# Attention, quantized feed-forward, Mamba and LoRA layers over eight sequences

A Trainium2 kernel in raw Bass, and a series of changes to it. Each change is traced through the code, then its result is given.

The kernel takes eight sequences of 256 × 128 through attention with extra line features, a block-quantized gated feed-forward, a Mamba scan and a LoRA feed-forward. On each engine `run` makes turns: turn `k` advances generators such as `prep` for sequence k + 2, `core` for k + 1 and the later stages for k and k - 1, and each generator yields a time key before its next group of instructions. The first and last turns are unrolled and the middle ones are one `Fori` loop. Matmul results go to the PSUM tensors `fr` and `bk` and are copied or reduced into SBUF by the scalar and vector engines, while the sync engine loads inputs and sends split bf16 values through `stack_dram` and `max_dram` into `stack`. Counted semaphores order the engines and the DMAs, and `Chain` objects serve dependent instructions of one engine.

## The inputs

The reference program's inputs, by name, type and shape:

~~~text
L0_attn_x: float32 [8, 256, 128]
L0_attn_qkv_w: float32 [128, 384]
L0_attn_qkv_b: float32 [384]
L0_attn_w1_write: float32 [128, 64]
L0_attn_w2_write: float32 [128, 64]
L0_attn_w1_read: float32 [128, 64]
L0_attn_w2_read: float32 [128, 64]
L0_attn_geo_w: float32 [128, 128]
L0_attn_geo_b: float32 [128]
L0_attn_gate_w: float32 [128, 16]
L0_attn_gate_b: float32 [16]
L0_attn_inc_scale: float32 [16]
L0_attn_out_w: float32 [128, 128]
L0_attn_out_b: float32 [128]
L0_ffn_w_gate: float32 [352, 128]
L0_ffn_w_up: float32 [352, 128]
L0_ffn_w_down: float32 [128, 352]
L1_attn_rms_w: float32 [128]
L1_attn_in_W: float32 [128, 512]
L1_attn_in_b: float32 [512]
L1_attn_conv_w: float32 [256, 4]
L1_attn_conv_b: float32 [256]
L1_attn_A_log: float32 [256, 16]
L1_attn_dbc_W: float32 [256, 48]
L1_attn_dbc_b: float32 [48]
L1_attn_dup_W: float32 [16, 256]
L1_attn_dup_b: float32 [256]
L1_attn_out_W: float32 [256, 128]
L1_attn_out_b: float32 [128]
L1_ffn_W1: float32 [512, 128]
L1_ffn_b1: float32 [512]
L1_ffn_W2: float32 [128, 512]
L1_ffn_b2: float32 [128]
L1_ffn_scale: float32 []
~~~

## The kernel

This version passes the check below. Parts that the changes do not touch are left out, as marked.

~~~python
import concourse.bass as bass
from concourse import mybir
from contextlib import ExitStack
F32 = mybir.dt.float32
BF16 = mybir.dt.bfloat16
I32 = mybir.dt.int32
ALU = mybir.AluOpType
ACT = mybir.ActivationFunctionType
AX = mybir.AxisListType
P = 128
BATCH, T, D = 8, 256, 128
TT = T // P
H, DH = 16, 8
NTERM = 9
KROWS = NTERM * DH
MROWS = 2
FF, BLK = 352, 16
FCH = [(0, 128), (128, 128), (256, 96)]
DI, N, KC, DTR = 256, 16, 4, 16
NC = DI // P
H1 = 512
RC = H1 // P
LR = 4
BIG = 1.0e30
ROUND = 1.5 * 2.0 ** 22
EXPONENT = 0x7F800000
T_S, U_S = 0.0, 1.25
T_ST, U_ST = 31.0, 1.75
T_NORM = 0.0
T_PREP = 3.0
T_END = 0.0
T_FFN, T_MAMBA, T_SCAN = 18.0, 45.0, 67.0
U_SCAN = 3.9
T_LORA = 32.0
LN_SHIFT = 20
class Chain:
    def __init__(self, eng, sem):
        self.eng, self.sem, self.count = eng, sem, 0
    def __call__(self, ins):
        self.count += 1
        ins.then_inc(self.sem, 1)
# ... lines 42 to 51 left out
def build(nc, x, qkv_w, qkv_b, w1_write, w2_write, w1_read, w2_read, geo_w, geo_b, gate_w, gate_b,
# ... lines 53 to 55 left out
    with ctx:
        def sb(name, shape, dt=F32):
            return ctx.enter_context(nc.sbuf_tensor(name, shape, dt))
        def sem(name):
            return ctx.enter_context(nc.semaphore(name))
# ... lines 61 to 137 left out
        combT = sb("combT", [P, T])
        zz = [sb(f"z{i}", [P, TT, D]) for i in range(3)]
        bn6 = [sb(f"bn6_{i}", [P, TT, 6]) for i in range(3)]
        mv = [sb(f"mv{i}", [P, TT, 2]) for i in range(3)]
        lnv = [sb(f"lnv{i}", [P, TT]) for i in range(3)]
        rstd = [sb(f"rstd{i}", [P, TT]) for i in range(3)]
        x1 = sb("x1", [P, TT, D])
        qamax = sb("qamax", [P, 80])
        qscale = sb("qscale", [P, 80])
        qrec = sb("qrec", [P, 80])
        qinv = sb("qinv", [P, 80])
        xq = sb("xq", [P, TT, D])
        xqT = sb("xqT", [P, T])
# ... lines 151 to 167 left out
        QO = 3 * TT * FF + 3 * T
        qn, qe = (shared[:, QO + i * (6 * D + FF):QO + (i + 1) * (6 * D + FF)] for i in range(2))
        CO, SO = 16 * T, 20 * T
        conv = shared[:, CO:CO + 4 * T].rearrange("p (k c t) -> p k c t", k=2, c=NC)
        dpre, dexp, drelu = (shared[:, o:o + NC * T].rearrange("p (c t) -> p c t", c=NC) for o in (SO, SO + NC * T, 8 * T))
        LO = (2 * LR + 1) * D
# ... lines 174 to 183 left out
        fr = ctx.enter_context(nc.psum_tensor("fr", [P, 4, 512], F32))
        bk = ctx.enter_context(nc.psum_tensor("bk", [P, 4, 512], F32))
        stack_dram = nc.dram_tensor("stack_dram", (4, 3, P, T), BF16, kind="Internal").ap()
        max_dram = nc.dram_tensor("max_dram", (2, MROWS, H, T), BF16, kind="Internal").ap()
        s_w = sem("weights_loaded")
        s_pool0, s_dve0, s_act0, s_pe0 = (sem(n) for n in ("pool_setup", "dve_setup", "act_setup", "pe_setup"))
        dve_chain, act_chain, pool_chain = sem("dve_chain"), sem("act_chain"), sem("pool_chain")
        x_loaded = sem("x_loaded")
        xT_ps, xT_sb = sem("xT_ps"), sem("xT_sb")
        qk_ps, vg_ps, lin_ps = sem("qk_ps"), sem("vg_ps"), sem("lin_ps")
        lin_sb, vals_qk = sem("lin_sb"), sem("vals_qk")
        gate_pre, gate_exp, v_sb = sem("gate_pre"), sem("gate_exp"), sem("v_sb")
        lin_sq, lin_ss, lin_rn, lin_n = (sem(n) for n in ("lin_sq", "lin_ss", "lin_rn", "lin_n"))
        xb_loaded, xb_sb, vraw_sb, cstd_sb = sem("xb_loaded"), sem("xb_sb"), sem("vraw_sb"), sem("cstd_sb")
        geoT_ps, vals_all = sem("geoT_ps"), sem("vals_all")
        hi_sb, rest1_sb, mid_sb, lo_sb = (sem(n) for n in ("hi_sb", "rest1_sb", "mid_sb", "lo_sb"))
        stack_w = sem("stack_w")
        stack_r = [sem("stack_qk_r"), sem("stack_lines_r")]
        s_ps, s_max = sem("s_ps"), sem("s_max")
        mx_sb = sem("mx_sb")
        mT_ps, m_sb, m_w = sem("mT_ps"), sem("m_sb"), sem("m_w")
        m_r = [sem("m_qk_r"), sem("m_lines_r")]
        st_ps, p_exp, p_mask, pv_ps = (sem(n) for n in ("st_ps", "p_exp", "p_mask", "pv_ps"))
        att_sb, attT_ps = sem("att_sb"), sem("attT_ps")
        comb_sb, combT_ps, combT_sb, ao_ps = (sem(n) for n in ("comb_sb", "combT_ps", "combT_sb", "ao_ps"))
        ln_mv = [sem("att_ln_mv"), sem("ln_mv"), sem("lora_ln_mv")]
        ln_rs = [sem("att_ln_rs"), sem("ln_rs"), sem("lora_ln_rs")]
        x1_sb, x1_read = sem("x1_sb"), sem("x1_read")
# ... lines 212 to 251 left out
        ALL_W = 16 * len(loads)
        def run(eng, chain, streams):
            def turn(k):
                if chain:
                    chain.restart()
                interleave([stream(k + ahead) for stream, ahead in streams
                            if not isinstance(k, int) or 0 <= k + ahead < BATCH])
            for k in range(-2, 1):
                turn(k)
            with eng.Fori(1, BATCH - 2) as k:
                turn(k)
            for k in range(BATCH - 2, BATCH + 1):
                turn(k)
        FIRST_STEPS = [(j, T_SCAN + j * U_SCAN) for j in range(4)]
        LAST_STEPS = [(j, T_END + (j - 4) * U_SCAN) for j in range(4, 8)]
        def is_first(b):
            return isinstance(b, int) and b == 0
        def heads(e):
            return [8 * (e // 2) + 2 * c + e % 2 for c in range(4)]
        @block.sync
        def _(sp):
            sp.wait_ge(s_pool0, 1)
            for dst, src in loads:
                sp.dma_start(dst, src, allow_slow_non_contiguous=True).then_inc(s_w, 16)
            def prep(f):
                yield T_PREP - 2
                if not is_first(f):
                    sp.wait_ge(xT_ps, f)
                sp.dma_start(x_tm[:], x[f].rearrange("(t p) n -> p t n", p=P)).then_inc(x_loaded, 16)
                for i, ready in enumerate((hi_sb, mid_sb, lo_sb)):
                    yield T_PREP + (19, 23.5, 26)[i]
                    sp.wait_ge(ready, f + 1)
                    sp.dma_start(stack_dram[:, i].rearrange("t p n -> p t n"), parts[:, i]).then_inc(stack_w, 16)
                for a in range(2):
                    yield T_ST + (12 * (a + 1) + 1) * U_ST
                    if a == 0:
                        sp.wait_ge(stack_w, f * 48 + 48)
                    if not is_first(f):
                        sp.wait_ge(st_ps, f * 24 - 12 + 12 * a)
                    for i in range(3):
                        rows = slice(i * 3 * DH, (i + 1) * 3 * DH)
                        sp.dma_start(stack[rows, 2 + a].rearrange("p h n -> p (h n)"),
                                     stack_dram[2 + a].rearrange("i (d h) n -> (i d) (h n)", d=DH)).then_inc(stack_r[a], 16)
                        for j in range(3):
                            rows = slice((3 * i + j) * DH, (3 * i + j + 1) * DH)
                            sp.dma_start(stack[rows, a].rearrange("p h n -> p (h n)"),
                                         stack_dram[a, i].rearrange("(d h) n -> d (h n)", d=DH)).then_inc(stack_r[a], 16)
            def core(f):
                for a in range(2):
                    yield T_S + 12 * (a + 1) * U_S + 2
                    sp.wait_ge(m_sb, f * 2 + a + 1)
                    sp.dma_start(max_dram[a].rearrange("i h n -> h i n"), mparts[:, a]).then_inc(m_w, 16)
                    yield T_S + 12 * (a + 1) * U_S + 4
                    sp.wait_ge(m_w, f * 32 + 16 * a + 16)
                    sp.dma_start(stack[KROWS:KROWS + MROWS, a].rearrange("p h n -> p (h n)"),
                                 max_dram[a].rearrange("i h n -> i (h n)")).then_inc(m_r[a], 16)
                    if a == 0:
                        yield T_S + 20 * U_S
                        if not is_first(f):
                            sp.wait_ge(ln_mv[0], f)
                        sp.dma_start(xb[:], x[f].rearrange("(t p) n -> p t n", p=P)).then_inc(xb_loaded, 16)
            def lora_ffn(b):
                yield T_LORA + 26
                sp.wait_ge(y_sb, b + 1)
                sp.dma_start(out[b].rearrange("(t p) n -> p t n", p=P), y_out[:]).then_inc(y_stored, 16)
            run(sp, None, ((prep, 2), (core, 1), (lora_ffn, -1)))
            sp.wait_ge(y_stored, 16 * (BATCH + 1))
        @block.gpsimd
        def _(pool):
            chain = Chain(pool, pool_chain)
            G = nc.gpsimd
            for t_, v in ((dupw[:], 0.0), (dbcb[:], 0.0), (wq_raw, 0.0)):
                last = G.memset(t_, v)
            last.then_inc(s_pool0, 1)
            for t_, v in ((ident, 0.0), (causal, 0.0), (cst, 1.0), (vz, 0.0), (xT, 0.0), (x1p, 0.0), (adisc, 0.0),
                          (linesn, 0.0), (lorasel, 0.0), (dbcw, 0.0)):
                last = G.memset(t_[:], v)
            chain(last)
            for k, v in ((0, 1.0e-5), (1, 1.0e-6), (2, 0.5 * LN_SHIFT * 0.6931471805599453)):
                G.memset(cst[:, k:k + 1], v)
            G.affine_select(out=ident[:], in_=ident[:], compare_op=ALU.not_equal, fill=1.0, base=0,
                            pattern=[[-1, P]], channel_multiplier=1)
            G.affine_select(out=causal[:], in_=causal[:], compare_op=ALU.is_ge, fill=-BIG, base=0,
                            pattern=[[-1, P]], channel_multiplier=1)
            for s in range(2):
                last = G.memset(vz[:, :, :, s::2, 16 * s + DH:16 * s + DH + 1].rearrange("p a t h o -> p (a t) h o"), 1.0)
            last.then_inc(s_pool0, 1)
            pool.wait_ge(s_pe0, 1)
            G.memset(stack_mem[:, H * T:], 1.0 + 0x3F80 / 2.0 ** 23).then_inc(y_stored, 16)
            def core(f):
                yield T_S + 1
                pool.wait_ge(vraw_sb, f * 2 + 2)
                if not is_first(f):
                    pool.wait_ge(pv_ps, f * 8)
                G.tensor_tensor(gpre[:], vraw[:, :, 2 * D:], bvg[:, 2 * D:].unsqueeze(1).to_broadcast([P, TT, H]), ALU.add).then_inc(gate_pre, 1)
                for a in range(2):
                    for s in range(2):
                        for t in range(TT):
                            last = G.tensor_tensor(
                                vz[:, a, t, s::2, 16 * s:16 * s + DH],
                                vraw[:, t, a * D:(a + 1) * D].rearrange("p (h d) -> p h d", d=DH)[:, s::2],
                                bvg[:, a * D:(a + 1) * D].rearrange("p (h d) -> p h d", d=DH)[:, s::2], ALU.add)
                last.then_inc(v_sb, 1)
                yield T_S + 22 * U_S
                pool.wait_ge(xb_loaded, f * 16 + 16)
                G.tensor_tensor(xb[:], xb[:], boutb[:].unsqueeze(1).to_broadcast([P, TT, D]), ALU.add).then_inc(xb_sb, 1)
                for g in range(8):
                    yield T_ST + 3 * (g + 1) * U_ST + 0.2
                    pool.wait_ge(p_exp, f * 24 + 3 * g + 3)
                    pool.sem_inc(mask_turn, 1)
                    k0 = probs[:, g % 3, 0:4 * T].rearrange("p (c q) -> p c q", q=T)[:, :, 0:P]
                    k1 = probs[:, g % 3, 4 * T:6 * T].rearrange("p (c q) -> p c q", q=P)
                    for blk in (k0, k1):
                        last = G.affine_select(out=blk, in_=blk, compare_op=ALU.is_ge, fill=0.0, base=0,
                                               pattern=[[0, 4], [1, P]], channel_multiplier=-1)
                    last.then_inc(p_mask, 1)
            def prep(f):
                yield T_PREP + 5.5
                pool.wait_ge(lin_sb, f * 2 + 2)
                v = plin[:].rearrange("p t (g k) h c -> p (t g) k h c", k=2)
                p1, p2 = v[:, :, 0], v[:, :, 1]
                B3 = [P, 2 * TT, H, 3]
                G.tensor_tensor(lt1[:, :, :, 0:3], p1[:, :, :, 0:1].to_broadcast(B3), p2[:, :, :, 1:4], ALU.mult)
                G.tensor_tensor(lt2[:, :, :, 0:3], p1[:, :, :, 1:4], p2[:, :, :, 0:1].to_broadcast(B3), ALU.mult)
                G.tensor_tensor(lt1[:, :, :, 3:6], p1[:, :, :, 2:5], p2[:, :, :, 3:6], ALU.mult)
                chain(G.tensor_tensor(lt2[:, :, :, 3:6], p1[:, :, :, 3:6], p2[:, :, :, 2:5], ALU.mult))
                chain(G.tensor_tensor(lines[:], lt1[:], lt2[:], ALU.subtract))
                G.tensor_tensor(lsq[:], lines[:], lines[:], ALU.mult).then_inc(lin_sq, 1)
                yield T_PREP + 14
                pool.wait_ge(lin_rn, f + 1)
                rn = lrn[:].rearrange("p (t g) h -> p t g h", g=2)
                ln = lines[:].rearrange("p (t g) h c -> p t g h c", g=2)
                chain(G.tensor_tensor(rn[:, :, 1], rn[:, :, 1], incb[:].unsqueeze(1).to_broadcast([P, TT, H]), ALU.mult))
                for t in range(TT):
                    for g, lo, to in ((0, 0, 0), (0, 3, 3), (1, 0, 3), (1, 3, 0)):
                        last = G.tensor_tensor(
                            linesn[:, t, g, to:to + 3, :], ln[:, t, g, :, lo:lo + 3].rearrange("p h c -> p c h"),
                            rn[:, t, g].unsqueeze(1).to_broadcast([P, 3, H]), ALU.mult)
                last.then_inc(lin_n, 1)
                yield T_PREP + 20
                pool.wait_ge(hi_sb, f + 1)
                G.tensor_tensor(rest1[:], vals[:], parts[:, 0], ALU.subtract).then_inc(rest1_sb, 1)
                yield T_PREP + 23.5
                pool.wait_ge(mid_sb, f + 1)
                pool.wait_ge(rest1_sb, f + 1)
                G.tensor_tensor(parts[:, 2], rest1[:], parts[:, 1], ALU.subtract).then_inc(lo_sb, 1)
            def scan(steps):
                def stream(b):
                    for j, at in steps:
                        yield at + U_SCAN
                        pool.wait_ge(hc_sb, b * 8 + j + 1)
                        G.tensor_tensor(hc[:, j % 2, 0], hc[:, j % 2, 0], hc[:, j % 2, 1], ALU.add).then_inc(hp_sb, 1)
                return stream
            run(pool, chain, ((prep, 2), (core, 1), (scan(FIRST_STEPS), 0), (scan(LAST_STEPS), -1)))
        @block.scalar
        def _(act):
            chain = Chain(act, act_chain)
            A = nc.scalar.activation
            act.wait_ge(s_w, ALL_W)
            act.wait_ge(s_pool0, 2)
            A(aexp_w[:], alog[:], ACT.Exp).then_inc(s_act0, 1)
            act.wait_ge(s_pe0, 1)
            for g in range(2):
                A(wguT[:, g, :], fr[:, g, 0:FF], ACT.Copy)
            A(wdT[:, 0:2, :], fr[:, 2, 0:2 * P].rearrange("p (c n) -> p c n", n=P), ACT.Copy)
# ... lines 417 to 419 left out
            def prep(f):
                yield T_PREP + 1
                act.wait_ge(xT_ps, f + 1)
                A(xT[:, 1:1 + T], fr[:, 3, 0:T], ACT.Copy).then_inc(xT_sb, 1)
                for t in range(TT):
                    yield T_PREP + 3.2 + 2 * t
                    act.wait_ge(lin_ps, f * 2 + t + 1)
                    A(plin[:, t].rearrange("p a h c -> p (a h c)"), fr[:, 3, 0:4 * H * 6], ACT.Copy).then_inc(lin_sb, 1)
                yield T_PREP + 7.5
                act.wait_ge(qk_ps, f + 1)
                A(vals[:, 0], fr[:, 3, 0:T], ACT.Identity, bias=bqk[:, 0:1])
                A(vals[:, 2], fr[:, 3, T:2 * T], ACT.Identity, bias=bqk[:, 1:2]).then_inc(vals_qk, 1)
                for t in range(TT):
                    yield T_PREP + 9.5 + 2 * t
                    act.wait_ge(vg_ps, f * 2 + t + 1)
                    if t == 0 and not is_first(f):
                        act.wait_ge(v_sb, f)
                    A(vraw[:, t], fr[:, 3, 0:2 * D + H], ACT.Copy).then_inc(vraw_sb, 1)
                yield T_PREP + 12
                act.wait_ge(lin_ss, f + 1)
                chain(A(lln[:], lss[:], ACT.Ln, scale=float(2 ** LN_SHIFT)))
                A(lrn[:], lln[:], ACT.Exp, scale=-0.5, bias=cst[:, 2:3]).then_inc(lin_rn, 1)
                yield T_PREP + 18.3
                act.wait_ge(geoT_ps, f + 1)
                A(vals[:, 1::2, :], fr[:, 3, :].rearrange("p (t n) -> p t n", n=T), ACT.Copy).then_inc(vals_all, 1)
                act.wait_ge(vals_all, f + 1)
                act.wait_ge(vals_qk, f + 1)
                A(parts[:, 0], vals[:], ACT.Copy).then_inc(hi_sb, 1)
                yield T_PREP + 22.5
                act.wait_ge(rest1_sb, f + 1)
                A(parts[:, 1], rest1[:], ACT.Copy).then_inc(mid_sb, 1)
            def core(f):
                yield T_S + 3
                act.wait_ge(gate_pre, f + 1)
                A(gexp[:], gpre[:], ACT.Exp, scale=-1.0).then_inc(gate_exp, 1)
                for n in range(24):
                    g = n // 3
                    yield T_ST + (n + 1) * U_ST
                    act.wait_ge(st_ps, f * 24 + n + 1)
                    if g >= 3 and n % 3 == 0:
                        act.wait_ge(pv_ps, f * 8 + g - 2)
                    A(probs[:, g % 3, (n % 3) * 512:(n % 3 + 1) * 512], fr[:, n % 2, :], ACT.Exp).then_inc(p_exp, 1)
                    if n in (13, 23):
                        a = n // 23
                        yield T_ST + (14.2 + 12 * a) * U_ST
                        act.wait_ge(pv_ps, f * 8 + 4 * (a + 1))
                        A(att[:, a], fr[:, 3, :], ACT.Copy).then_inc(att_sb, 1)
            def ln_rstd(w, count):
                act.wait_ge(ln_mv[w], count)
                chain(A(lnv[w][:], mv[w][:, :, 1], ACT.Ln, bias=cst[:, 0:1]))
                A(rstd[w][:], lnv[w][:], ACT.Exp, scale=-0.5).then_inc(ln_rs[w], 1)
            def norm(f):
                yield T_NORM + 6
# ... lines 473 to 476 left out
            def ffn_mamba(b):
                yield T_FFN + 3.5
                act.wait_ge(xqT_ps, b + 1)
                A(xqT[:], bk[:, 0, 0:T], ACT.Copy).then_inc(xqT_sb, 1)
                yield T_FFN + 7
                act.wait_ge(gu_ps, b + 1)
                A(sgate, bk[:, 0:2, 0:FF], ACT.Silu).then_inc(sg_sb, 1)
                yield T_FFN + 17.5
                act.wait_ge(hqT_ps, b + 1)
                A(hqT[:, 0:2, :], bk[:, 0, :].rearrange("p (c n) -> p c n", n=T), ACT.Copy)
                A(hqT[0:96, 2, :], bk[0:96, 1, 0:T], ACT.Copy).then_inc(hqT_sb, 1)
                yield T_FFN + 22.5
                ln_rstd(1, b * 2 + 1)
                yield T_MAMBA
                act.wait_ge(rms_ms, b + 1)
                chain(A(lnv[1][:], rms[:], ACT.Ln, bias=cst[:, 1:2], scale=1.0 / D))
                A(rstd[1][:], lnv[1][:], ACT.Exp, scale=-0.5).then_inc(rms_rs, 1)
                yield T_MAMBA + 3
                act.wait_ge(hxT_ps, b + 1)
                A(hxT[:], bk[:, 0, 0:T], ACT.Copy).then_inc(hxT_sb, 1)
                yield T_MAMBA + 7
                act.wait_ge(proj_ps, b + 1)
# ... lines 499 to 503 left out
                for c in range(NC):
                    last = A(xc[:, c], conv[:, (KC - 1) % 2, c], ACT.Silu, bias=convb[:, c:c + 1])
                last.then_inc(xc_sb, 1)
                for c in range(NC):
                    last = A(gsilu[:, c], bk[:, 2, c * T:(c + 1) * T], ACT.Silu, bias=inb[:, NC + c:NC + c + 1])
                last.then_inc(gsilu_sb, 1)
                yield T_MAMBA + 15
                act.wait_ge(dbc_ps, b + 1)
                A(dbc[:], bk[:, 0, 0:T], ACT.Identity, bias=dbcb[:, 0:1]).then_inc(dbc_sb, 1)
                yield T_MAMBA + 17
                act.wait_ge(dl_ps, b + 1)
                for c in range(NC):
                    last = A(dpre[:, c], bk[:, 1, c * T:(c + 1) * T], ACT.Identity, bias=dupb[:, c:c + 1])
# ... lines 517 to 519 left out
                chain(A(dexp, dexp, ACT.Exp, scale=-1.0))
                A(dexp, dexp, ACT.Ln, bias=cst[:, 3:4]).then_inc(dln_sb, 1)
            def scan(steps):
                def stream(b):
                    for j, at in steps:
                        yield at - 0.5
                        if j == 0:
                            act.wait_ge(delta_sb, b + 1)
                        if j >= 4 or not is_first(b):
                            act.wait_ge(hc_sb, b * 8 + j - 3)
                        for n in range(2):
                            for c in range(NC):
                                last = A(adisc[:, j % 4, n, c, 1:T], delta[:, c, 1:T], ACT.Exp, scale=amat[:, c, 2 * j + n:2 * j + n + 1])
                        last.then_inc(ad_sb, 1)
                return stream
# ... lines 535 to 537 left out
            def lora_ffn(b):
# ... lines 539 to 548 left out
                    act.wait_ge(h1_ps, b * 2 + i + 1)
                    for c in (2 * i, 2 * i + 1):
                        last = A(h1T[:, c], fr[:, 2, (c % 2) * T:(c % 2 + 1) * T], ACT.Identity, bias=b1c[:, c:c + 1])
                    last.then_inc(h1_pre, 1)
                act.wait_ge(h1_pre, b * 2 + 2)
                A(h1T, h1T, ACT.Gelu).then_inc(h1_sb, 1)
                yield T_LORA + 18.5
                ln_rstd(2, b + 1)
            run(act, chain, ((prep, 2), (core, 1), (norm, 0), (ffn_mamba, 0), (scan(FIRST_STEPS), 0),
                             (scan(LAST_STEPS), -1), (mamba_out, -1), (lora_ffn, -1)))
        @block.vector
        def _(dve):
            chain = Chain(dve, dve_chain)
            V = nc.vector
            def quantize(dst, src, nblk, width):
                e, xn = qe[:, 0:width], qn[:, 0:width]
                am, s, r, inv = (a[:, 0:nblk] for a in (qamax, qscale, qrec, qinv))
                def by_block(a):
                    return a.rearrange("p (n k) -> p n k", k=BLK)
                def spread(a):
                    return a.unsqueeze(2).to_broadcast([P, nblk, BLK])
                chain(V.tensor_reduce(am, by_block(src), AX.X, ALU.max, apply_absolute_value=True))
                chain(V.tensor_scalar(s, am, 1.0 / 6.0, 1.0e-12, ALU.mult, ALU.max))
                chain(V.reciprocal(r, s))
                chain(V.tensor_scalar(inv, r, 1.0 - 2.0 ** -22, None, ALU.mult))
                chain(V.tensor_tensor(by_block(xn), by_block(src), spread(inv), ALU.mult))
                chain(V.tensor_scalar(e.bitcast(I32), xn.bitcast(I32), EXPONENT, None, ALU.bitwise_and))
                chain(V.tensor_scalar(e, e, 1.0, ROUND, ALU.max, ALU.mult))
                chain(V.tensor_tensor(xn, xn, e, ALU.add))
                chain(V.tensor_tensor(xn, xn, e, ALU.subtract))
                return V.tensor_tensor(by_block(dst), by_block(xn), spread(s), ALU.mult)
            def layer_norm(w, count, dst, at, free=None):
                for t in range(TT):
                    last = V.bn_stats(bn6[w][:, t], zz[w][:, t])
                chain(last)
                for t in range(TT):
                    last = V.bn_aggr(mv[w][:, t], bn6[w][:, t])
                last.then_inc(ln_mv[w], 1)
                yield at
                if free:
                    dve.wait_ge(*free)
                dve.wait_ge(ln_rs[w], count)
                for t in range(TT):
                    last = V.tensor_scalar(dst[:, t], zz[w][:, t], mv[w][:, t, 0:1], rstd[w][:, t:t + 1], ALU.subtract, ALU.mult)
                return last
            dve.wait_ge(s_w, ALL_W)
            dve.wait_ge(s_pool0, 2)
            V.tensor_copy(ident_bf[:], ident[:])
            chain(V.tensor_tensor(bcrest[:, 0:2 * N], ident[:, 0:2 * N], ident[:, 2 * N:4 * N], ALU.add))
# ... lines 598 to 608 left out
            V.tensor_scalar(inW[:], inW[:], rmsw[:, 0:1], None, ALU.mult)
            for r in range(3):
                V.tensor_copy(dbcw[:, :, r * 2 * N:(r + 1) * 2 * N], dbcw_raw[:, :, DTR:])
            V.tensor_copy(dbcw[:, :, 6 * N:6 * N + DTR], dbcw_raw[:, :, 0:DTR])
            dve.wait_ge(s_act0, 1)
            V.tensor_scalar(amat[:], aexp_w[:], -1.0, None, ALU.mult)
            quantize(wq_q, wq_raw, (6 * D + FF) // BLK, 6 * D + FF).then_inc(s_dve0, 1)
            dve.wait_ge(s_act0, 2)
            def prep(f):
                yield T_PREP + 10
                dve.wait_ge(lin_sq, f + 1)
                chain(V.tensor_reduce(lss[:], lsq[:], AX.X, ALU.add))
                V.tensor_scalar(lss[:], lss[:], 1.0e-24, None, ALU.max).then_inc(lin_ss, 1)
            def core(f):
                for n in range(24):
                    a, e, i = n // 12, n // 3 % 4, n % 3
                    yield T_S + (n + 1) * U_S
                    hd = slice(heads(e)[0], heads(e)[3] + 1, 2)
                    dve.wait_ge(s_ps, f * 24 + n + 1)
                    V.tensor_reduce(mx[:, a, i, hd], fr[:, n % 2, :].rearrange("p (h n) -> p h n", n=P), AX.X, ALU.max).then_inc(s_max, 1)
                    if n % 12 == 11:
                        dve.wait_ge(s_max, f * 24 + n + 1)
                        V.tensor_tensor(mx1[:, a], mx[:, a, 1], mx[:, a, 2], ALU.max).then_inc(mx_sb, 1)
                        yield T_S + (n + 1) * U_S + 1.6
                        dve.wait_ge(mT_ps, f * 2 + a + 1)
                        mt = fr[0:H, 2, 0:T]
                        chain(V.tensor_scalar(mparts[:, a, 0], mt, -1.0, None, ALU.mult))
                        V.scalar_tensor_tensor(mparts[:, a, 1], mt, -1.0, mparts[:, a, 0], ALU.mult, ALU.subtract).then_inc(m_sb, 1)
                    if n == 15:
                        dve.wait_ge(gate_exp, f + 1)
                        chain(V.tensor_scalar(gden[:], gexp[:], 1.0, None, ALU.add))
                        chain(V.reciprocal(gsig[:], gden[:]))
                        chain(V.tensor_reduce(gsum[:], gsig[:], AX.X, ALU.add))
                        V.tensor_scalar(gcoef[:, 0], gsum[:], -1.0 / H, 1.0, ALU.mult, ALU.add)
                        chain(V.tensor_scalar(gcoef[:, 1], gsum[:], 1.0 / H, None, ALU.mult))
            def norm(f):
                for a, dst in ((0, cstd), (1, cgeo)):
# ... lines 646 to 651 left out
                    V.tensor_tensor(dst[:].rearrange("p t h d -> p (t h) d"), o[:, :, 0:DH],
                                    r.unsqueeze(2).to_broadcast([P, TT * H, DH]), ALU.mult).then_inc(cstd_sb, 1)
                dve.wait_ge(cstd_sb, f * 2 + 2)
                V.tensor_tensor(comb[:], cstd[:].rearrange("p t h d -> p t (h d)"), cgeo[:].rearrange("p t h d -> p t (h d)"), ALU.add).then_inc(comb_sb, 1)
                yield T_NORM + 8
                dve.wait_ge(ao_ps, f + 1)
                dve.wait_ge(xb_sb, f + 1)
                chain(V.tensor_tensor(zz[0][:], fr[:, 2, 0:T].rearrange("p (t n) -> p t n", n=D), xb[:], ALU.add))
                chain((yield from layer_norm(0, f + 1, x1, T_NORM + 10.5)))
            def flat(a):
                return a.rearrange("p t n -> p (t n)")
            def sum_of(w, bank, other):
                chain(V.tensor_tensor(zz[w][:], bank[:, 0:T].rearrange("p (t n) -> p t n", n=D), other[:], ALU.add))
            def ffn_mamba(b):
                yield T_FFN
                quantize(flat(xq[:]), flat(x1[:]), T // BLK, T).then_inc(xq_sb, 1)
                yield T_FFN + 8
                dve.wait_ge(sg_sb, b + 1)
                chain(V.tensor_tensor(hff, sgate, bk[:, 2:4, 0:FF], ALU.mult))
                quantize(flat(hq), flat(hff), TT * FF // BLK, TT * FF).then_inc(hq_sb, 1)
                yield T_FFN + 21.5
                dve.wait_ge(ffn_ps, b + 1)
                sum_of(1, bk[:, 2], x1)
                chain((yield from layer_norm(1, b * 2 + 1, x2, T_FFN + 24)))
                z = zz[1]
                chain(V.tensor_tensor(z[:], x2[:], x2[:], ALU.mult))
                V.tensor_reduce(rms[:], z[:], AX.X, ALU.add).then_inc(rms_ms, 1)
                V.scalar_tensor_tensor(x2b[:], x2[:], 2.0, moutb[:].unsqueeze(1).to_broadcast([P, TT, D]), ALU.mult, ALU.add)
                yield T_MAMBA + 1
                dve.wait_ge(rms_rs, b + 1)
                for t in range(TT):
                    last = V.tensor_scalar(hx[:, t], x2[:, t], rstd[1][:, t:t + 1], None, ALU.mult)
                last.then_inc(hx_sb, 1)
                yield T_MAMBA + 8
                dve.wait_ge(x1p_sb, b + 1)
                for k in range(KC):
                    for c in range(NC):
                        if k == 0:
                            last = V.tensor_scalar(conv[:, 0, c], x1p[:, c, 0:T], convw[:, c, 0:1], None, ALU.mult)
                        else:
                            last = V.scalar_tensor_tensor(conv[:, k % 2, c], x1p[:, c, k:k + T], convw[:, c, k:k + 1],
                                                          conv[:, (k - 1) % 2, c], ALU.mult, ALU.add)
                    if k < KC - 1:
# ... lines 695 to 698 left out
                R = 6 * N
# ... lines 700 to 708 left out
                dve.wait_ge(dln_sb, b + 1)
                V.tensor_tensor(delta[:], drelu, dexp, ALU.add).then_inc(delta_sb, 1)
                dve.wait_ge(delta_sb, b + 1)
                dve.wait_ge(xc_sb, b + 1)
                chain(V.tensor_tensor(u[:], delta[:], xc[:], ALU.mult))
            S4 = [P, 2, NC, T]
            def row(m):
                return bk[:, m % 3, :].rearrange("p (n t) -> p n t", t=T).unsqueeze(2).to_broadcast(S4)
            def scan(steps):
                def stream(b):
                    for j, at in steps:
                        yield at
                        dve.wait_ge(bc_ps, b * 16 + 2 * j + 1)
                        V.tensor_tensor(bx[:, j % 2], u[:].unsqueeze(1).to_broadcast(S4), row(2 * j), ALU.mult).then_inc(bx_sb, 1)
                        yield at + 0.3 * U_SCAN
                        dve.wait_ge(bx_sb, b * 8 + j + 1)
                        dve.wait_ge(ad_sb, b * 8 + j + 1)
                        chain(V.tensor_tensor_scan(hs[:, j % 2].rearrange("p n c t -> p (n c t)"),
                                                   adisc[:, j % 4].rearrange("p n c t -> p (n c t)"),
                                                   bx[:, j % 2].rearrange("p n c t -> p (n c t)"), 0.0, ALU.mult, ALU.add))
                        yield at + 0.6 * U_SCAN
                        dve.wait_ge(bc_ps, b * 16 + 2 * j + 2)
                        if j >= 2:
                            dve.wait_ge(y_ps, b * 8 + j - 1)
                        V.tensor_tensor(hc[:, j % 2], hs[:, j % 2], row(2 * j + 1), ALU.mult).then_inc(hc_sb, 1)
                return stream
            def mamba_out(b):
# ... lines 736 to 741 left out
                sum_of(1, bk[:, 0], x2b)
                (yield from layer_norm(1, b * 2 + 2, x3, T_END + 20.5)).then_inc(x3_sb, 1)
                dve.wait_ge(x3_sb, b + 1)
                V.tensor_tensor(x3b[:], x3[:], b2b[:].unsqueeze(1).to_broadcast([P, TT, D]), ALU.add)
            def lora_ffn(b):
                yield T_LORA + 7.2
                dve.wait_ge(lo_ps, b * 2 + 1)
                V.scalar_tensor_tensor(w1e, fr[:, 2, :], lscale[:, 0:1], w1T[:], ALU.mult, ALU.add).then_inc(weff, 1)
                yield T_LORA + 9.3
                dve.wait_ge(lo_ps, b * 2 + 2)
# ... lines 752 to 756 left out
                sum_of(2, fr[:, 2], x3b)
                (yield from layer_norm(2, b + 1, y_out, T_LORA + 20, (y_stored, b * 16 + 16))).then_inc(y_sb, 1)
            run(dve, chain, ((prep, 2), (core, 1), (norm, 0), (ffn_mamba, 0), (scan(FIRST_STEPS), 0),
                             (scan(LAST_STEPS), -1), (mamba_out, -1), (lora_ffn, -1)))
        @block.tensor
        def _(pe):
            def mm(o, lhsT, rhs, start=True, stop=True, **kw):
                return nc.tensor.matmul(o, lhsT, rhs, start=start, stop=stop, **kw)
# ... lines 765 to 768 left out
            pe.wait_ge(s_w, ALL_W)
            pe.wait_ge(s_dve0, 1)
            for g in range(2):
                for c, (lo, n) in enumerate(FCH):
# ... lines 773 to 781 left out
            def prep(f):
                yield T_PREP
                pe.wait_ge(x_loaded, f * 16 + 16)
                if not isinstance(f, int) or f >= 2:
                    pe.wait_ge(att_sb, f * 2 - 2)
                for t in range(TT):
                    last = tr(fr[:, 3, t * P:(t + 1) * P], x_tm[:, t])
                last.then_inc(xT_ps, 1)
                W = wl[:].rearrange("p a h c -> p (a h c)")
                for t in range(TT):
                    yield T_PREP + 2 + 2 * t
                    if t == 0:
                        pe.wait_ge(xT_sb, f + 1)
                    else:
                        pe.wait_ge(lin_sb, f * 2 + 1)
                    mm(fr[:, 3, 0:H * 6], xT[:, t * P:(t + 1) * P], W[:, 0:H * 6])
                    mm(fr[:, 3, H * 6:4 * H * 6], xT[:, 1 + t * P:1 + (t + 1) * P], W[:, H * 6:]).then_inc(lin_ps, 1)
                yield T_PREP + 6
                pe.wait_ge(lin_sb, f * 2 + 2)
                for s in range(2):
                    last = mm(fr[:, 3, s * T:(s + 1) * T], wqk[:, s].rearrange("p d h -> p (d h)"), xT[:, 1:1 + T])
                last.then_inc(qk_ps, 1)
                for t in range(TT):
                    yield T_PREP + 8.5 + 2 * t
                    if t == 0:
                        pe.wait_ge(vals_qk, f + 1)
                    else:
                        pe.wait_ge(vraw_sb, f * 2 + 1)
                    mm(fr[:, 3, 0:2 * D + H], xT[:, 1 + t * P:1 + (t + 1) * P], wvg[:]).then_inc(vg_ps, 1)
                yield T_PREP + 17
                pe.wait_ge(lin_n, f + 1)
                pe.wait_ge(vraw_sb, f * 2 + 2)
                for g in range(2):
                    for t in range(TT):
                        last = tr(fr[:, 3, (1 - g) * T + t * P:(1 - g) * T + (t + 1) * P], linesn[:, t, g].rearrange("p d h -> p (d h)"))
                last.then_inc(geoT_ps, 1)
            def core(f):
                cz = causal[:].unsqueeze(1).to_broadcast([P, 4, P])
                for n in range(24):
                    a, g, i = n // 12, n // 3, n % 3
                    q, kt = ((0, 0), (1, 1), (1, 0))[i]
                    yield T_S + n * U_S
                    if n % 12 == 0:
                        pe.wait_ge(stack_r[a], f * 192 + 192)
                    if n == 0 and not is_first(f):
                        pe.wait_ge(p_exp, f * 24)
                    if n >= 2:
                        pe.wait_ge(s_max, f * 24 + n - 1)
                    if i < 2:
                        mm(fr[:, n % 2, :], ident_bf[:], cz, stop=False)
# ... lines 832 to 835 left out
                    if n % 12 == 11:
                        yield T_S + (n + 1) * U_S + 0.7
                        pe.wait_ge(mx_sb, f * 2 + a + 1)
                        if a == 1:
                            pe.wait_ge(m_sb, f * 2 + 1)
                        elif not is_first(f):
                            pe.wait_ge(ln_mv[0], f)
                        for t in range(TT):
                            last = tr(fr[0:H, 2, t * P:(t + 1) * P], mx1[:, a] if t else mx[:, a, 0])
                        last.then_inc(mT_ps, 1)
                R = KROWS + MROWS
                def weigh(g):
# ... lines 848 to 861 left out
                                      tile_position=(0, 32 * c))
                    last.then_inc(pv_ps, 1)
                for n in range(24):
                    a, g, i = n // 12, n // 3, n % 3
                    yield T_ST + n * U_ST
                    if n % 12 == 0:
                        pe.wait_ge(m_r[a], f * 16 + 16)
                    if n < 2:
                        pe.wait_ge(s_max, f * 24 + 23 + n)
                    else:
                        pe.wait_ge(p_exp, f * 24 + n - 1)
                    hd = heads(g % 4)
                    if i < 2:
# ... lines 875 to 886 left out
            def norm(f):
                for a in range(2):
                    yield T_NORM + 2.5 * a
                    if a == 0:
# ... lines 891 to 893 left out
                        elif f < 2:
                            pe.wait_ge(m_sb, f * 2 + 2)
                    else:
                        pe.wait_ge(cstd_sb, f * 2 + 1)
# ... lines 898 to 910 left out
                last.then_inc(ao_ps, 1)
            def transposed(bank, src):
                for t in range(TT):
                    last = tr(bank[:, t * P:(t + 1) * P], src[:, t])
                return last
            def spread(b, m):
                for n in range(2):
                    r = (m % 2) * N + 2 * (m // 2) + n
                    last = mm(bk[:, m % 3, n * T:(n + 1) * T], bcsel[0:6 * N, r:r + 1].to_broadcast([6 * N, P]), bcparts[0:6 * N])
                last.then_inc(bc_ps, 1)
            def ffn_mamba(b):
                yield T_FFN + 3
                pe.wait_ge(xq_sb, b + 1)
                if not is_first(b):
                    pe.wait_ge(ln_mv[1], b * 2)
                transposed(bk[:, 0], xq).then_inc(xqT_ps, 1)
                yield T_FFN + 4.5
                pe.wait_ge(xqT_sb, b + 1)
# ... lines 929 to 932 left out
                yield T_FFN + 16
                pe.wait_ge(hq_sb, b + 1)
                for c, (lo, n) in enumerate(FCH):
                    for t in range(TT):
# ... lines 937 to 968 left out
            def scan(steps):
                def stream(b):
                    for j, at in steps:
                        yield at + 0.4 * U_SCAN
                        if 2 * j + 3 < 2 * N // 2:
                            pe.wait_ge(bx_sb, b * 8 + j + 1)
                            spread(b, 2 * j + 3)
                        yield at + 0.9 * U_SCAN
                        if 2 * j + 4 < 2 * N // 2:
                            pe.wait_ge(hc_sb, b * 8 + j + 1)
                            spread(b, 2 * j + 4)
                        yield at + 1.4 * U_SCAN
                        pe.wait_ge(hp_sb, b * 8 + j + 1)
                        mm(bk[:, 3, :], ident[:], hc[:, j % 2, 0].rearrange("p c t -> p (c t)"), start=(j == 0), stop=(j == 7)).then_inc(y_ps, 1)
                return stream
# ... lines 984 to 990 left out
            def lora_ffn(b):
                yield T_LORA
                pe.wait_ge(x3_sb, b + 1)
                pe.wait_ge(m_sb, min(b * 2 + 6, 2 * BATCH) if isinstance(b, int) else b * 2 + 6)
                pe.wait_ge(ln_mv[0], min(b + 2, BATCH) if isinstance(b, int) else b + 2)
                transposed(fr[:, 2], x3)
# ... lines 997 to 1027 left out
_INS = ['L0_attn_x', 'L0_attn_qkv_w', 'L0_attn_qkv_b', 'L0_attn_w1_write', 'L0_attn_w2_write', 'L0_attn_w1_read',
# ... lines 1029 to 1033 left out
_OUTS = [((8, 256, 128), 'float32')]
def kernel(**inputs):
# ... lines 1036 to 1041 left out
    for name in _INS:
# ... lines 1043 to 1046 left out
        args.append(nc.dram_tensor(f"in_{name}_dram", a.shape, _mybir.dt.from_np(a.dtype), kind="ExternalInput").ap())
    for i, (shape, dtype) in enumerate(_OUTS):
        dt = _mybir.dt.from_np(_np.dtype(dtype))
        args.append(nc.dram_tensor(f"out_{i}_dram", shape, dt, kind="ExternalOutput").ap())
# ... lines 1051 to 1055 left out
~~~

## The check

Each version is built for the chip and then run in the instruction-level simulator with its race detector on. The run must end, and the outputs must be finite and agree with the reference within bounds. A version can fail by a data race (a PSUM bank conflict among them), a semaphore race, a deadlock, NaN or inf, wrong values, a read of memory that it has not written, or a refusal by the build. The simulator fills memory that was never written with NaN and refuses most reads of bytes that still belong to an earlier tile.

## Change 1, to the kernel above

~~~diff
--- before.py
+++ after.py
@@ -197,12 +197,10 @@
         xb_loaded, xb_sb, vraw_sb, cstd_sb = sem("xb_loaded"), sem("xb_sb"), sem("vraw_sb"), sem("cstd_sb")
         geoT_ps, vals_all = sem("geoT_ps"), sem("vals_all")
         hi_sb, rest1_sb, mid_sb, lo_sb = (sem(n) for n in ("hi_sb", "rest1_sb", "mid_sb", "lo_sb"))
-        stack_w = sem("stack_w")
-        stack_r = [sem("stack_qk_r"), sem("stack_lines_r")]
+        stack_w, stack_r = sem("stack_w"), sem("stack_r")
         s_ps, s_max = sem("s_ps"), sem("s_max")
         mx_sb = sem("mx_sb")
-        mT_ps, m_sb, m_w = sem("mT_ps"), sem("m_sb"), sem("m_w")
-        m_r = [sem("m_qk_r"), sem("m_lines_r")]
+        mT_ps, m_sb, m_w, m_r = sem("mT_ps"), sem("m_sb"), sem("m_w"), sem("m_r")
         st_ps, p_exp, p_mask, pv_ps = (sem(n) for n in ("st_ps", "p_exp", "p_mask", "pv_ps"))
         att_sb, attT_ps = sem("att_sb"), sem("attT_ps")
         comb_sb, combT_ps, combT_sb, ao_ps = (sem(n) for n in ("comb_sb", "combT_ps", "combT_sb", "ao_ps"))
@@ -291,11 +289,11 @@
                     for i in range(3):
                         rows = slice(i * 3 * DH, (i + 1) * 3 * DH)
                         sp.dma_start(stack[rows, 2 + a].rearrange("p h n -> p (h n)"),
-                                     stack_dram[2 + a].rearrange("i (d h) n -> (i d) (h n)", d=DH)).then_inc(stack_r[a], 16)
+                                     stack_dram[2 + a].rearrange("i (d h) n -> (i d) (h n)", d=DH)).then_inc(stack_r, 16)
                         for j in range(3):
                             rows = slice((3 * i + j) * DH, (3 * i + j + 1) * DH)
                             sp.dma_start(stack[rows, a].rearrange("p h n -> p (h n)"),
-                                         stack_dram[a, i].rearrange("(d h) n -> d (h n)", d=DH)).then_inc(stack_r[a], 16)
+                                         stack_dram[a, i].rearrange("(d h) n -> d (h n)", d=DH)).then_inc(stack_r, 16)
             def core(f):
                 for a in range(2):
                     yield T_S + 12 * (a + 1) * U_S + 2
@@ -304,7 +302,7 @@
                     yield T_S + 12 * (a + 1) * U_S + 4
                     sp.wait_ge(m_w, f * 32 + 16 * a + 16)
                     sp.dma_start(stack[KROWS:KROWS + MROWS, a].rearrange("p h n -> p (h n)"),
-                                 max_dram[a].rearrange("i h n -> i (h n)")).then_inc(m_r[a], 16)
+                                 max_dram[a].rearrange("i h n -> i (h n)")).then_inc(m_r, 16)
                     if a == 0:
                         yield T_S + 20 * U_S
                         if not is_first(f):
@@ -822,7 +820,7 @@
                     q, kt = ((0, 0), (1, 1), (1, 0))[i]
                     yield T_S + n * U_S
                     if n % 12 == 0:
-                        pe.wait_ge(stack_r[a], f * 192 + 192)
+                        pe.wait_ge(stack_r, f * 384 + 192 * a + 192)
                     if n == 0 and not is_first(f):
                         pe.wait_ge(p_exp, f * 24)
                     if n >= 2:
@@ -865,7 +863,7 @@
                     a, g, i = n // 12, n // 3, n % 3
                     yield T_ST + n * U_ST
                     if n % 12 == 0:
-                        pe.wait_ge(m_r[a], f * 16 + 16)
+                        pe.wait_ge(m_r, f * 32 + 16 * a + 16)
                     if n < 2:
                         pe.wait_ge(s_max, f * 24 + 23 + n)
                     else:
~~~

The change replaces the two-element lists `stack_r` and `m_r` with one semaphore each and makes the tensor engine wait for cumulative counts. Two things are to be checked: whether `stack_r` can reach `f * 384 + 192` only after all twelve a = 0 loads into `stack` have landed, and whether `m_r` can reach `f * 32 + 16` only after the a = 0 load of the `max_dram` rows has landed.

In `prep(f)` on the sync engine each `a` issues, for three values of `i`, one load into `stack[rows, 2 + a]` and three into `stack[rows, a]`: 12 loads, 192 increments, all on `stack_r`. For f = 0, `if not is_first(f)` drops the `st_ps` wait, and in turn k = -2 `prep` is that engine's only stream. The 12 loads of a = 1 therefore follow those of a = 0 with no wait between, and 384 increments are in flight.

The tensor engine's first wait is for 0 × 384 + 0 + 192 = 192. The Trainium skill's DMA page says that completion is not in issue order and that a later DMA's engines can fill a shared count. Eleven loads of a = 0 plus one of a = 1 also make 192, so the wait can pass while an a = 0 load is still writing: a semaphore race.

Between the two `m_r` loads `core` waits on `m_sb` and `m_w`, and past f = 0 on `ln_mv[0]`, none raised by the first load, so 16 is not tied to a = 0 either. The tensor engine's `m_r` wait stands in `core`'s second loop, so the `stack_r` wait is met first.

Verdict: it fails with a semaphore race.

Result: the version failed with a semaphore race.

~~~text
SemaphoreRace: PE (I-3118) waits for semaphore $134 stack_r >= 192, which can be met by SP (I-118) (incremented it to 16), SP (I-119) (incremented it to 32), SP (I-120) (incremented it to 48), SP (I-121) (incremented it to 64), SP (I-122) (incremented it to 80), SP (I-123) (incremented it to 96), SP (I-124) (incremented it to 112), SP (I-125) (incremented it to 128), SP (I-126) (incremented it to 144), SP (I-127) (incremented it to 160), SP (I-128) (incremented it to 176), SP (I-129) (incremented it to 192) and also by SP (I-123) (incremented it to 96), SP (I-124) (incremented it to 112), SP (I-125) (incremented it to 128), SP (I-126) (incremented it to 144), SP (I-127) (incremented it to 160), SP (I-128) (incremented it to 176), SP (I-129) (incremented it to 192), SP (I-130) (incremented it to 208), SP (I-131) (incremented it to 224), SP (I-132) (incremented it to 240), SP (I-133) (incremented it to 256), SP (I-134) (incremented it to 272): on hardware the wait may pass after either.
~~~

## Change 2, to the kernel above

This one passes the check and is taken as given; a later change starts from it.

~~~diff
--- before.py
+++ after.py
@@ -141,6 +141,7 @@
         mv = [sb(f"mv{i}", [P, TT, 2]) for i in range(3)]
         lnv = [sb(f"lnv{i}", [P, TT]) for i in range(3)]
         rstd = [sb(f"rstd{i}", [P, TT]) for i in range(3)]
+        newt = sb("newt", [P, 2 * TT * H])
         x1 = sb("x1", [P, TT, D])
         qamax = sb("qamax", [P, 80])
         qscale = sb("qscale", [P, 80])
@@ -193,7 +194,7 @@
         qk_ps, vg_ps, lin_ps = sem("qk_ps"), sem("vg_ps"), sem("lin_ps")
         lin_sb, vals_qk = sem("lin_sb"), sem("vals_qk")
         gate_pre, gate_exp, v_sb = sem("gate_pre"), sem("gate_exp"), sem("v_sb")
-        lin_sq, lin_ss, lin_rn, lin_n = (sem(n) for n in ("lin_sq", "lin_ss", "lin_rn", "lin_n"))
+        lin_sq, lin_ss, lin_rn, lin_rr, lin_n = (sem(n) for n in ("lin_sq", "lin_ss", "lin_rn", "lin_rr", "lin_n"))
         xb_loaded, xb_sb, vraw_sb, cstd_sb = sem("xb_loaded"), sem("xb_sb"), sem("vraw_sb"), sem("cstd_sb")
         geoT_ps, vals_all = sem("geoT_ps"), sem("vals_all")
         hi_sb, rest1_sb, mid_sb, lo_sb = (sem(n) for n in ("hi_sb", "rest1_sb", "mid_sb", "lo_sb"))
~~~

## Change 3, on top of change 2

~~~diff
--- before.py
+++ after.py
@@ -32,6 +32,7 @@
 T_FFN, T_MAMBA, T_SCAN = 18.0, 45.0, 67.0
 U_SCAN = 3.9
 T_LORA = 32.0
+LN_EPS, RMS_EPS = 1.0e-5, 1.0e-6
 LN_SHIFT = 20
 class Chain:
     def __init__(self, eng, sem):
@@ -328,7 +329,7 @@
                           (linesn, 0.0), (lorasel, 0.0), (dbcw, 0.0)):
                 last = G.memset(t_[:], v)
             chain(last)
-            for k, v in ((0, 1.0e-5), (1, 1.0e-6), (2, 0.5 * LN_SHIFT * 0.6931471805599453)):
+            for k, v in ((0, LN_EPS), (1, RMS_EPS), (2, 0.5 * LN_SHIFT * 0.6931471805599453)):
                 G.memset(cst[:, k:k + 1], v)
             G.affine_select(out=ident[:], in_=ident[:], compare_op=ALU.not_equal, fill=1.0, base=0,
                             pattern=[[-1, P]], channel_multiplier=1)
@@ -379,7 +380,7 @@
                 chain(G.tensor_tensor(lines[:], lt1[:], lt2[:], ALU.subtract))
                 G.tensor_tensor(lsq[:], lines[:], lines[:], ALU.mult).then_inc(lin_sq, 1)
                 yield T_PREP + 14
-                pool.wait_ge(lin_rn, f + 1)
+                pool.wait_ge(lin_rr, f + 1)
                 rn = lrn[:].rearrange("p (t g) h -> p t g h", g=2)
                 ln = lines[:].rearrange("p (t g) h c -> p t g h c", g=2)
                 chain(G.tensor_tensor(rn[:, :, 1], rn[:, :, 1], incb[:].unsqueeze(1).to_broadcast([P, TT, H]), ALU.mult))
@@ -408,6 +409,9 @@
         def _(act):
             chain = Chain(act, act_chain)
             A = nc.scalar.activation
+            def exp_ln_tables():
+                nc.scalar.preload_act_table_set("natural_log_exp_and_others")
+            exp_ln_tables()
             act.wait_ge(s_w, ALL_W)
             act.wait_ge(s_pool0, 2)
             A(aexp_w[:], alog[:], ACT.Exp).then_inc(s_act0, 1)
@@ -450,6 +454,7 @@
                 act.wait_ge(rest1_sb, f + 1)
                 A(parts[:, 1], rest1[:], ACT.Copy).then_inc(mid_sb, 1)
             def core(f):
+                exp_ln_tables()
                 yield T_S + 3
                 act.wait_ge(gate_pre, f + 1)
                 A(gexp[:], gpre[:], ACT.Exp, scale=-1.0).then_inc(gate_exp, 1)
@@ -482,6 +487,7 @@
                 yield T_FFN + 7
                 act.wait_ge(gu_ps, b + 1)
                 A(sgate, bk[:, 0:2, 0:FF], ACT.Silu).then_inc(sg_sb, 1)
+                exp_ln_tables()
                 yield T_FFN + 17.5
                 act.wait_ge(hqT_ps, b + 1)
                 A(hqT[:, 0:2, :], bk[:, 0, :].rearrange("p (c n) -> p c n", n=T), ACT.Copy)
@@ -490,7 +496,7 @@
                 ln_rstd(1, b * 2 + 1)
                 yield T_MAMBA
                 act.wait_ge(rms_ms, b + 1)
-                chain(A(lnv[1][:], rms[:], ACT.Ln, bias=cst[:, 1:2], scale=1.0 / D))
+                chain(A(lnv[1][:], rms[:], ACT.Ln, bias=cst[:, 1:2]))
                 A(rstd[1][:], lnv[1][:], ACT.Exp, scale=-0.5).then_inc(rms_rs, 1)
                 yield T_MAMBA + 3
                 act.wait_ge(hxT_ps, b + 1)
@@ -508,6 +514,7 @@
                 for c in range(NC):
                     last = A(gsilu[:, c], bk[:, 2, c * T:(c + 1) * T], ACT.Silu, bias=inb[:, NC + c:NC + c + 1])
                 last.then_inc(gsilu_sb, 1)
+                exp_ln_tables()
                 yield T_MAMBA + 15
                 act.wait_ge(dbc_ps, b + 1)
                 A(dbc[:], bk[:, 0, 0:T], ACT.Identity, bias=dbcb[:, 0:1]).then_inc(dbc_sb, 1)
@@ -553,6 +560,7 @@
                     last.then_inc(h1_pre, 1)
                 act.wait_ge(h1_pre, b * 2 + 2)
                 A(h1T, h1T, ACT.Gelu).then_inc(h1_sb, 1)
+                exp_ln_tables()
                 yield T_LORA + 18.5
                 ln_rstd(2, b + 1)
             run(act, chain, ((prep, 2), (core, 1), (norm, 0), (ffn_mamba, 0), (scan(FIRST_STEPS), 0),
@@ -578,6 +586,11 @@
                 chain(V.tensor_tensor(xn, xn, e, ALU.add))
                 chain(V.tensor_tensor(xn, xn, e, ALU.subtract))
                 return V.tensor_tensor(by_block(dst), by_block(xn), spread(s), ALU.mult)
+            def refine(r, v, eps, t):
+                chain(V.scalar_tensor_tensor(t, v, eps, r, ALU.add, ALU.mult))
+                chain(V.tensor_tensor(t, t, r, ALU.mult))
+                chain(V.tensor_scalar(t, t, -0.5, 1.5, ALU.mult, ALU.add))
+                chain(V.tensor_tensor(r, r, t, ALU.mult))
             def layer_norm(w, count, dst, at, free=None):
                 for t in range(TT):
                     last = V.bn_stats(bn6[w][:, t], zz[w][:, t])
@@ -589,6 +602,7 @@
                 if free:
                     dve.wait_ge(*free)
                 dve.wait_ge(ln_rs[w], count)
+                refine(rstd[w][:], mv[w][:, :, 1], LN_EPS, newt[:, 0:TT])
                 for t in range(TT):
                     last = V.tensor_scalar(dst[:, t], zz[w][:, t], mv[w][:, t, 0:1], rstd[w][:, t:t + 1], ALU.subtract, ALU.mult)
                 return last
@@ -620,6 +634,13 @@
                 dve.wait_ge(lin_sq, f + 1)
                 chain(V.tensor_reduce(lss[:], lsq[:], AX.X, ALU.add))
                 V.tensor_scalar(lss[:], lss[:], 1.0e-24, None, ALU.max).then_inc(lin_ss, 1)
+                yield T_PREP + 13
+                dve.wait_ge(lin_rn, f + 1)
+                L = [a[:].rearrange("p t h -> p (t h)") for a in (lrn, lss)]
+                chain(V.tensor_tensor(newt[:], L[1], L[0], ALU.mult))
+                chain(V.tensor_tensor(newt[:], newt[:], L[0], ALU.mult))
+                chain(V.tensor_scalar(newt[:], newt[:], -0.5, 1.5, ALU.mult, ALU.add))
+                V.tensor_tensor(lrn[:].rearrange("p t h -> p (t h)"), L[0], newt[:], ALU.mult).then_inc(lin_rr, 1)
             def core(f):
                 for n in range(24):
                     a, e, i = n // 12, n // 3 % 4, n % 3
@@ -676,10 +697,12 @@
                 chain((yield from layer_norm(1, b * 2 + 1, x2, T_FFN + 24)))
                 z = zz[1]
                 chain(V.tensor_tensor(z[:], x2[:], x2[:], ALU.mult))
-                V.tensor_reduce(rms[:], z[:], AX.X, ALU.add).then_inc(rms_ms, 1)
+                chain(V.tensor_reduce(rms[:], z[:], AX.X, ALU.add))
+                V.tensor_scalar(rms[:], rms[:], 1.0 / D, None, ALU.mult).then_inc(rms_ms, 1)
                 V.scalar_tensor_tensor(x2b[:], x2[:], 2.0, moutb[:].unsqueeze(1).to_broadcast([P, TT, D]), ALU.mult, ALU.add)
                 yield T_MAMBA + 1
                 dve.wait_ge(rms_rs, b + 1)
+                refine(rstd[1][:], rms[:], RMS_EPS, newt[:, 0:TT])
                 for t in range(TT):
                     last = V.tensor_scalar(hx[:, t], x2[:, t], rstd[1][:, t:t + 1], None, ALU.mult)
                 last.then_inc(hx_sb, 1)
~~~

The change adds Newton steps on the vector engine to the reciprocal square roots, moves the `1.0 / D` scaling into `rms`, and preloads the exp/ln table set. Two things are to be checked: whether every write and read of the shared `newt` and the in-place `rstd` and `lrn` is ordered through `chain`, `lin_rr` and `ln_rs`, and whether each activation runs with a set that holds its function.

Only the vector engine touches `newt`. `refine` has no yield and wraps its four operations in `chain`, the fence on which `quantize` hangs nine dependent steps. The block in `prep` has no yield either; its last, unchained operation only reads `newt`, and a chained vector operation, with its wait, stands between it and any later write.

For `rstd`, `bn_aggr` raises `ln_mv`, the scalar engine writes `rstd` and raises `ln_rs`, and `refine` follows `dve.wait_ge(ln_rs[w], count)`; its chained last step precedes the normalising `tensor_scalar`. On the `rms` path it follows `dve.wait_ge(rms_rs, b + 1)` and precedes the `tensor_scalar` into `hx` in the same way. For `lrn` the line is `lin_rn`, vector update, `lin_rr`, and the pool engine now waits for `lin_rr`, raised once per f. The chained sum in `rms` is scaled by `1.0 / D` before `rms_ms`, and `ACT.Ln` drops its scale, so its argument is still the mean square plus `RMS_EPS`.

The set `natural_log_exp_and_others` holds exp and ln. Silu and Gelu are not in question: the build places a load before every activation that needs one, and a preload carries no tensor and no semaphore. Both places hold.

Verdict: it passes the check.

Result: the version passed the check.

## Change 4, on top of change 3

~~~diff
--- before.py
+++ after.py
@@ -569,7 +569,7 @@
         def _(dve):
             chain = Chain(dve, dve_chain)
             V = nc.vector
-            def quantize(dst, src, nblk, width):
+            def quantize(dst, src, nblk, width, done, at=0.0, step=0.0):
                 e, xn = qe[:, 0:width], qn[:, 0:width]
                 am, s, r, inv = (a[:, 0:nblk] for a in (qamax, qscale, qrec, qinv))
                 def by_block(a):
@@ -580,12 +580,16 @@
                 chain(V.tensor_scalar(s, am, 1.0 / 6.0, 1.0e-12, ALU.mult, ALU.max))
                 chain(V.reciprocal(r, s))
                 chain(V.tensor_scalar(inv, r, 1.0 - 2.0 ** -22, None, ALU.mult))
+                yield at + step
                 chain(V.tensor_tensor(by_block(xn), by_block(src), spread(inv), ALU.mult))
+                yield at + 2 * step
                 chain(V.tensor_scalar(e.bitcast(I32), xn.bitcast(I32), EXPONENT, None, ALU.bitwise_and))
                 chain(V.tensor_scalar(e, e, 1.0, ROUND, ALU.max, ALU.mult))
+                yield at + 3 * step
                 chain(V.tensor_tensor(xn, xn, e, ALU.add))
                 chain(V.tensor_tensor(xn, xn, e, ALU.subtract))
-                return V.tensor_tensor(by_block(dst), by_block(xn), spread(s), ALU.mult)
+                yield at + 4 * step
+                V.tensor_tensor(by_block(dst), by_block(xn), spread(s), ALU.mult).then_inc(done, 1)
             def refine(r, v, eps, t):
                 chain(V.scalar_tensor_tensor(t, v, eps, r, ALU.add, ALU.mult))
                 chain(V.tensor_tensor(t, t, r, ALU.mult))
@@ -627,7 +631,8 @@
             V.tensor_copy(dbcw[:, :, 6 * N:6 * N + DTR], dbcw_raw[:, :, 0:DTR])
             dve.wait_ge(s_act0, 1)
             V.tensor_scalar(amat[:], aexp_w[:], -1.0, None, ALU.mult)
-            quantize(wq_q, wq_raw, (6 * D + FF) // BLK, 6 * D + FF).then_inc(s_dve0, 1)
+            for _ in quantize(wq_q, wq_raw, (6 * D + FF) // BLK, 6 * D + FF, s_dve0):
+                pass
             dve.wait_ge(s_act0, 2)
             def prep(f):
                 yield T_PREP + 10
@@ -686,23 +691,21 @@
                 chain(V.tensor_tensor(zz[w][:], bank[:, 0:T].rearrange("p (t n) -> p t n", n=D), other[:], ALU.add))
             def ffn_mamba(b):
                 yield T_FFN
-                quantize(flat(xq[:]), flat(x1[:]), T // BLK, T).then_inc(xq_sb, 1)
+                yield from quantize(flat(xq[:]), flat(x1[:]), T // BLK, T, xq_sb, T_FFN, 0.5)
                 yield T_FFN + 8
                 dve.wait_ge(sg_sb, b + 1)
                 chain(V.tensor_tensor(hff, sgate, bk[:, 2:4, 0:FF], ALU.mult))
-                quantize(flat(hq), flat(hff), TT * FF // BLK, TT * FF).then_inc(hq_sb, 1)
+                yield from quantize(flat(hq), flat(hff), TT * FF // BLK, TT * FF, hq_sb, T_FFN + 9, 1.4)
                 yield T_FFN + 21.5
                 dve.wait_ge(ffn_ps, b + 1)
                 sum_of(1, bk[:, 2], x1)
                 chain((yield from layer_norm(1, b * 2 + 1, x2, T_FFN + 24)))
                 z = zz[1]
                 chain(V.tensor_tensor(z[:], x2[:], x2[:], ALU.mult))
-                chain(V.tensor_reduce(rms[:], z[:], AX.X, ALU.add))
-                V.tensor_scalar(rms[:], rms[:], 1.0 / D, None, ALU.mult).then_inc(rms_ms, 1)
+                V.tensor_reduce(rms[:], z[:], AX.X, ALU.add).then_inc(rms_ms, 1)
                 V.scalar_tensor_tensor(x2b[:], x2[:], 2.0, moutb[:].unsqueeze(1).to_broadcast([P, TT, D]), ALU.mult, ALU.add)
                 yield T_MAMBA + 1
                 dve.wait_ge(rms_rs, b + 1)
-                refine(rstd[1][:], rms[:], RMS_EPS, newt[:, 0:TT])
                 for t in range(TT):
                     last = V.tensor_scalar(hx[:, t], x2[:, t], rstd[1][:, t:t + 1], None, ALU.mult)
                 last.then_inc(hx_sb, 1)
~~~

The change turns `quantize` into a generator that yields between its steps, and removes the `1.0 / D` scaling and `refine` call on the `rms` path. Two things are to be checked: whether no stream interleaved at the new yields writes `qn`, `qe` or the block-scale buffers, and whether the value that `ACT.Ln` reads from `rms` with bias `cst[:, 1:2]` is the mean square.

`quantize` is called once in the setup, where `for _ in quantize(` exhausts it, and twice in `ffn_mamba` through `yield from`, one call after the other. Each turn has at most one `ffn_mamba` stream, and no printed line of another vector stream names `qn`, `qe`, `qamax`, `qscale`, `qrec` or `qinv`. `conv` starts at column 16 × 256 = 4096 of `shared`, inside `qe` (4000 to 5120), but the same generator writes it after both calls. Every new yield follows a chained operation, and the vector engine's `scan` steps, which write `hs` and `hc` in `shared`, have keys below `T_FFN` or from `T_SCAN` on, so this place holds.

`V.tensor_reduce(rms[:], z[:], AX.X, ALU.add)` leaves in `rms` the sum of the squares of `x2` over D = 128 elements, and now raises `rms_ms` itself. In the version it starts from, the scalar engine's line is `chain(A(lnv[1][:], rms[:], ACT.Ln, bias=cst[:, 1:2]))`, with no scale, and the only division by D was the vector line removed here.

The logarithm therefore sees 128 times the mean square, and `rstd[1]` is too small by the square root of 128, about 11.3. `hx` shrinks by that factor before the Mamba projection, while the residual `x2b` keeps its size, so the output values are wrong.

Verdict: it gives wrong values.

Result: the version gave wrong values.

~~~text
output 0 (8, 256, 128): relative error 2.657e-01 (under 2e-2 is asked for); farthest at (7, 127, 31): 0.5851530432701111 for -2.771141290664673
~~~

## Change 5, on top of change 3

~~~diff
--- before.py
+++ after.py
@@ -487,7 +487,6 @@
                 yield T_FFN + 7
                 act.wait_ge(gu_ps, b + 1)
                 A(sgate, bk[:, 0:2, 0:FF], ACT.Silu).then_inc(sg_sb, 1)
-                exp_ln_tables()
                 yield T_FFN + 17.5
                 act.wait_ge(hqT_ps, b + 1)
                 A(hqT[:, 0:2, :], bk[:, 0, :].rearrange("p (c n) -> p c n", n=T), ACT.Copy)
~~~

The change removes the `exp_ln_tables()` call that follows the `ACT.Silu` into `sgate` in `ffn_mamba`. Two things are to be checked: whether `ln_rstd(1, b * 2 + 1)` still runs its `ACT.Ln` and `ACT.Exp` with a table set that holds them, and whether the activations of other streams interleaved after that Silu, such as the `ACT.Exp` into `probs`, also find their function in the active set.

After the Silu into `sgate`, `ffn_mamba` goes on at `T_FFN + 17.5` with two `ACT.Copy` evacuations, and at `T_FFN + 22.5` `ln_rstd(1, b * 2 + 1)` issues `ACT.Ln` and then `ACT.Exp`. The Trainium skill's ScalarE page says that copy is in every set, that `natural_log_exp_and_others` has both exp and ln, and that a pass of the compiler back end puts a load before every activation that needs one. That load does not depend on a preload in the source, so the Ln and Exp find their tables.

The Silu has key 18 + 7 = 25. In `core`, the Exp into `probs` for n = 0 has key 31 + 1.75 = 32.75, before `ln_rstd` at 40.5, so it can be the first to need exp after the Silu. The same pass serves it, whichever stream issues it.

`exp_ln_tables()` names no tensor, raises no semaphore and is not passed to `chain`. Its removal changes no count of `sg_sb`, `ln_rs` or `p_exp`, and the order of the remaining activations stays.

Verdict: it passes the check.

Result: the version passed the check.
